# A change to a kernel

A Trainium2 kernel in raw Bass. Each change is traced through the code before it is run; then its result is given, and at the end why.

## The inputs

From the reference program:

~~~python
kernel_name = 'mk_hybrid_d1_jaxref_r8_ea57d9'
~~~

The reference program's inputs, by name, type and shape:

~~~text
L0_attn_a_x: float32 [4, 512, 128]
L0_attn_a_log_Lam_real: float32 [64]
L0_attn_a_Lam_imag: float32 [64]
L0_attn_a_B_real: float32 [64, 128]
L0_attn_a_B_imag: float32 [64, 128]
L0_attn_a_C_real: float32 [128, 64]
L0_attn_a_C_imag: float32 [128, 64]
L0_attn_a_D: float32 [128]
L0_attn_a_log_dt: float32 [1]
L0_attn_a_W_out: float32 [128, 128]
L0_attn_a_b_out: float32 [128]
L0_attn_b_Wq: float32 [128, 1024]
L0_attn_b_Wk: float32 [128, 1024]
L0_attn_b_Wv: float32 [128, 1024]
L0_attn_b_Wo: float32 [1024, 128]
L0_attn_b_rel_bias_table: float32 [32, 16]
L0_ffn_router_w: float32 [8, 128]
L0_ffn_w_gate: float32 [8, 128, 256]
L0_ffn_w_up: float32 [8, 128, 256]
L0_ffn_w_down: float32 [8, 256, 128]
~~~

## The kernel

This version passes the check below. Parts that the changes do not touch are left out, as marked.

~~~python
import math
from contextlib import ExitStack
import concourse.bass as bass
from concourse import mybir
import numpy as np
F32 = mybir.dt.float32
F32R = mybir.dt.float32r
U32 = mybir.dt.uint32
ACT = mybir.ActivationFunctionType
ALU = mybir.AluOpType
P = 128
BANK = 512
# ... lines 13 to 24 left out
def build(nc, t, out):
    B, S, D = t["x"].shape
    N = t["ssm_cols"].shape[0] // 2
    E, _, FH = t["w_gate"].shape
    NB, H = t["table"].shape
    DK = t["Wv"].shape[1] // H
    TILES = B * S // P
    QT = S // P
    CH = TILES // QT
    PAIRS = H // 2
    STEPS = H * QT
    MT = FH // P
# ... lines 37 to 45 left out
    with ExitStack() as ctx:
# ... lines 47 to 50 left out
        psum = ctx.enter_context(nc.psum_tensor("psum", [P, 8, BANK], F32))
        bank = [psum[:, i, :] for i in range(8)]
# ... lines 53 to 56 left out
        ident = sb("ident", [P, P])
# ... lines 58 to 111 left out
        def expert_buffers(k, hid_hi, hid_lo, hid, silu, y_sum, w_hi, w_lo, w_raw, routing, gate_all):
            n = TILES * E
            return {
# ... lines 115 to 123 left out
                "logits": place(routing, f"logits{k}", [P, TILES, E]),
                "top": place(routing + n, f"top{k}", [P, TILES, E]),
                "topi": place(routing + 2 * n, f"topi{k}", [P, TILES, E], U32),
                "pick": place(routing + 3 * n, f"pick{k}", [P, 2, TILES, E]),
                "gates": place(routing + 5 * n, f"gates{k}", [P, TILES, E]),
# ... lines 129 to 133 left out
        R = lambda kb: REST + kb * KB
        IN_BAND = lambda kb: BAND_AT + kb * KB
        MEM = [
            expert_buffers(0, hid_hi=R(0), hid_lo=R(8), hid=R(16), silu=R(32), y_sum=R(36),
                           w_hi=[R(44), R(47), R(84)], w_lo=[R(50), R(53), R(41)], w_raw=R(56), routing=R(62),
                           gate_all=R(68)),
            expert_buffers(1, hid_hi=QK_AT, hid_lo=QK_AT + H * P, hid=IN_BAND(40), silu=WV_AT, y_sum=R(0),
                           w_hi=[IN_BAND(6), IN_BAND(9), R(68)], w_lo=[IN_BAND(12), IN_BAND(15), R(71)],
# ... lines 142 to 151 left out
        gates_dram = [nc.dram_tensor(f"gates_{k}", (TILES, E, P), F32, kind="Internal").ap() for k in range(2)]
        bias_dram = nc.dram_tensor("bias_rows", (H, 2 * BANK), F32, kind="Internal").ap()
        x_in = [sem(f"x_in{c}") for c in range(CH)]
# ... lines 155 to 182 left out
        m_o = sem("m_o")
        m_x = sem("m_x")
        def ln_sems(k):
            return {n: sem(f"ln{k}_{n}") for n in ("dve", "rs", "xn", "t", "hi", "lo")}
# ... lines 187 to 193 stand in the diff
        MOE = [moe_sems(k) for k in range(2)]
        a_p = sem("a_p")
        a_ph = sem("a_ph")
        a_pl = sem("a_pl")
# ... lines 198 to 212 left out
        s_out = sem("s_out")
# ... lines 214 to 230 left out
        def ln_start(dve, k, c0, c1):
            tiles = slice(c0 * QT, c1 * QT)
            ln_link(dve, k, nc.vector.tensor_scalar(var[:, tiles], mv[:, tiles, 1], LN_EPS, None, ALU.add))
            ln_link(dve, k, nc.vector.tensor_scalar(rstd[:, tiles].bitcast(U32), var[:, tiles].bitcast(U32), -0.5,
                                                    RSQRT_START, ALU.mult, ALU.add))
        def ln_newton(dve, k, c0, c1):
            tiles = slice(c0 * QT, c1 * QT)
# ... lines 238 to 240 left out
            ln_link(dve, k, nc.vector.scalar_tensor_tensor(out=rstd[:, tiles], in0=newt[:, tiles], scalar=1.5,
                                                           in1=rstd[:, tiles], op0=ALU.add, op1=ALU.mult))
# ... lines 243 to 246 left out
        def ln_shift(dve, k, c0, c1):
            tiles = slice(c0 * QT, c1 * QT)
# ... lines 249 to 255 left out
        def ln_norm(dve, k, n0, n1):
            for n in range(n0, n1):
                last = nc.vector.tensor_scalar(xn[:, n, :], x[:, n, :], mv[:, n, 0:1], rstd[:, n:n + 1],
                                               ALU.subtract, ALU.mult)
# ... lines 260 to 267 left out
        def ln_turn(pe, k, c, home):
            pe.wait_ge(LN[k]["xn"], c + 1)
            for j in range(QT):
                last = nc.tensor.transpose(bank[home][:, j * P:(j + 1) * P], xn[:, c * QT + j, :], ident[:, :])
            last.then_inc(LN[k]["t"], 1)
        def ln_whole(act, k, c, home):
            act.wait_ge(LN[k]["t"], c + 1)
            nc.scalar.copy(xf[:, c * BANK:(c + 1) * BANK], bank[home][:, :]).then_inc(LN[k]["hi"], 1)
        def ln_high(act, k, c, home):
            act.wait_ge(LN[k]["t"], c + 1)
            nc.scalar.copy(xh[:, c * BANK:(c + 1) * BANK], bank[home][:, :]).then_inc(LN[k]["hi"], 1)
        def ln_low(dve, k, c, home):
            dve.wait_ge(LN[k]["hi"], c + 1)
            sl = slice(c * BANK, (c + 1) * BANK)
            nc.vector.tensor_tensor(xl[:, sl], bank[home][:, :], xh[:, sl].bitcast(F32),
                                    ALU.subtract).then_inc(LN[k]["lo"], 1)
# ... lines 284 to 290 stand in the diff
        def of_pair(i, pair):
            return [(2 * i + odd, c) for odd, c in pair]
        LATER = of_pair(2, BY_EXPERT) + of_pair(3, PAIRWISE)
        ORDER = [of_pair(0, BY_CHUNK) + of_pair(1, BY_EXPERT) + LATER, LAST_CHUNK_LATE + LATER]
        assert HALF == 4 and all(len(set(o)) == len(o) == STEPS_K for o in ORDER)
        FIRST = [[min(s for s in range(STEPS_K) if o[s][0] == e) for e in range(E)] for o in ORDER]
        LAST = [[max(s for s in range(STEPS_K) if o[s][0] == e) for e in range(E)] for o in ORDER]
        W_BUFS = 3
        DEEP = 4
        GATES_STEP = 6
        PIECES = [(0, FH), (FH, 2 * FH), (2 * FH, EW)]
        SPLIT_AT = [[None, None, 4, 7, 10, 14, 17, 20], [None, None, 3, 9, 12, 15, 18, 21]]
        def splits(k, s):
            return [(e, s - SPLIT_AT[k][e]) for e in range(2, E) if 0 <= s - SPLIT_AT[k][e] < 3]
# ... lines 305 to 307 left out
        def route_logits(pe, k, c, home):
            pe.wait_ge(LN[2 * k + 1]["lo"], c + 1)
            pe.wait_ge(s_rw, 1)
            for j in range(QT):
                tok = slice((c * QT + j) * P, (c * QT + j + 1) * P)
                dst, both = bank[home][:, j * 2 * E:(j + 1) * 2 * E], rw[:, :, :].rearrange("p r e -> p (r e)")
# ... lines 314 to 316 left out
        def route_turn(pe, k, part):
            c0, c1 = ROUTED[k][part]
            pe.wait_ge(MOE[k]["gt_in"], part + 1)
            nc.tensor.transpose(bank[TURN_BANK[k][part]][0:(c1 - c0) * QT * E, 0:P],
                                MEM[k]["gates"][:, c0 * QT:c1 * QT, :].rearrange("p n e -> p (n e)"),
                                ident[:, :]).then_inc(MOE[k]["gt_t"], 1)
        def route_spread(pe, k, c):
            q = MOE[k]
            part = [c0 <= c < c1 for c0, c1 in ROUTED[k]].index(True)
            pe.wait_ge(q["gt_in"], part + 1)
            if TURN_BANK[k][part] == 4 + c:
                pe.wait_ge(q["gt_c"], part + 1)
            for j in range(QT):
                n = c * QT + j
                last = nc.tensor.transpose(bank[4 + c][:, j * P:(j + 1) * P],
                                           MEM[k]["gates"][:, n, 0:1].to_broadcast([P, P]), ident[:, :])
            last.then_inc(q["gb"], 1)
        def route_exp(act, k, part):
            c0, c1 = ROUTED[k][part]
            act.wait_ge(MOE[k]["rt"], ROUTE_LINKS * part + 2)
            sl = slice(c0 * QT, c1 * QT)
            nc.scalar.activation(MEM[k]["gw"][:, sl, :], MEM[k]["top"][:, sl, 0:2], ACT.Exp,
                                 scale=-1.0).then_inc(MOE[k]["ex"], 1)
        def gates_copy(act, k, part):
            c0, c1 = ROUTED[k][part]
            rows = (c1 - c0) * QT * E
            act.wait_ge(MOE[k]["gt_t"], part + 1)
            nc.scalar.copy(MEM[k]["gatesT"][0:rows, part, :],
                           bank[TURN_BANK[k][part]][0:rows, 0:P]).then_inc(MOE[k]["gt_c"], 1)
# ... lines 346 to 351 left out
        def route_sum(dve, k, c, home):
            dve.wait_ge(MOE[k]["lg"], c + 1)
            part = [c0 <= c < c1 for c0, c1 in ROUTED[k]].index(True)
            src = bank[home][:, 0:QT * 2 * E].rearrange("p (n r e) -> p n e r", n=QT, r=2)
            last = nc.vector.tensor_reduce(MEM[k]["logits"][:, c * QT:(c + 1) * QT, :], src, mybir.AxisListType.X,
                                           ALU.add)
# ... lines 358 to 361 left out
        def route_max(dve, k, part):
            m, (c0, c1) = MEM[k], ROUTED[k][part]
# ... lines 364 to 366 left out
        def route_index(dve, k, part, c0, c1):
            m = MEM[k]
# ... lines 369 to 372 left out
        def route_weights(dve, k, part):
            m, (c0, c1) = MEM[k], ROUTED[k][part]
            tiles, sl = (c1 - c0) * QT, slice(c0 * QT, c1 * QT)
            gw, gsum = m["gw"][:, sl, :], m["gsum"][:, sl, :]
            link = lambda ins: route_link(dve, k, part, ins)
            link(nc.vector.tensor_copy(m["topf"][:, sl, :], m["topi"][:, sl, 0:2]))
            dve.wait_ge(MOE[k]["ex"], part + 1)
            link(nc.vector.tensor_scalar(gw, gw, 1.0, None, ALU.add))
            link(nc.vector.reciprocal(gw, gw))
            link(nc.vector.tensor_tensor(gsum, gw[:, :, 0:1], gw[:, :, 1:2], ALU.add))
            link(nc.vector.tensor_scalar(gsum, gsum, GATE_EPS, None, ALU.add))
            link(nc.vector.reciprocal(gsum, gsum))
            link(nc.vector.tensor_tensor(gw, gw, gsum.to_broadcast([P, tiles, 2]), ALU.mult))
        def route_pick(dve, k, part):
            m, (c0, c1) = MEM[k], ROUTED[k][part]
            tiles, sl = (c1 - c0) * QT, slice(c0 * QT, c1 * QT)
            pick = [m["pick"][:, r, sl] for r in range(2)]
            iota_all = iota8[:, :].unsqueeze(1).to_broadcast([P, tiles, E])
            for r in range(2):
                last = nc.vector.tensor_tensor(pick[r], iota_all, m["topf"][:, sl, r:r + 1].to_broadcast([P, tiles, E]),
                                               ALU.is_equal)
            route_link(dve, k, part, last)
            for r in range(2):
                last = nc.vector.tensor_tensor(pick[r], pick[r], m["gw"][:, sl, r:r + 1].to_broadcast([P, tiles, E]),
                                               ALU.mult)
            route_link(dve, k, part, last)
            nc.vector.tensor_tensor(m["gates"][:, sl, :], pick[0], pick[1], ALU.add).then_inc(MOE[k]["gt_in"], 1)
            assert route_done[k][part] == ROUTE_LINKS
        def weights_of(k, e):
            return MEM[k]["w_hi"][e % W_BUFS], MEM[k]["w_lo"][e % W_BUFS]
        def gate_up(pe, k, s, half):
            q, (e, c) = MOE[k], ORDER[k][s]
            w_hi, w_lo = weights_of(k, e)
            tok = slice(c * BANK, (c + 1) * BANK)
            if half == 0 and s == FIRST[k][e]:
                pe.wait_ge(q["wu"], e + 1)
            if half == 0 and e == 0:
                pe.wait_ge(LN[2 * k + 1]["lo"], c + 1)
            if s > 0:
                pe.wait_ge(q["mul"], 2 * s - 1 + half)
            for w, name in ((0, "g"), (1, "u")):
                col = slice(w * FH + half * P, w * FH + (half + 1) * P)
                three(pe, bank[2 * half + w][:, :], w_hi[:, col], w_lo[:, col], xh[:, tok],
                      xl[:, tok]).then_inc(q[name], 1)
# ... lines 417 to 423 stand in the diff
                col = slice(2 * FH + h * D, 2 * FH + (h + 1) * D)
                hh, hl = m["hid_hi"][:, s % 2, h, :], m["hid_lo"][:, s % 2, h, :]
                for n, (w, r) in enumerate(((w_hi, hh), (w_hi, hl), (w_lo, hh))):
                    last = nc.tensor.matmul(bank[4 + c][:, :], w[:, col], r, start=(e == 0 and h == n == 0),
                                            stop=(h == MT - 1 and n == 2), skip_group_check=True)
            last.then_inc(q["d"], 1)
        def expert_step(pe, k, s):
            gate_up(pe, k, s, 0)
            down(pe, k, s - LAG)
            gate_up(pe, k, s, 1)
        def sums_turn(pe, k, c):
            pe.wait_ge(MOE[k]["y"], c + 1)
            for n in range(QT):
                last = nc.tensor.transpose(bank[4 + c][:, n * P:(n + 1) * P], MEM[k]["y_sum"][:, c, n * P:(n + 1) * P],
                                           ident[:, :])
# ... lines 439 to 445 stand in the diff
            expert_step(pe, k, END + 5)
            expert_step(pe, k, END + 6)
            sums_turn(pe, k, 1)
            gate_up(pe, k, END + 7, 0)
            down(pe, k, END + 5)
# ... lines 451 to 456 stand in the diff
            if s > 0:
                act.wait_ge(q["mul"], 2 * s - 1 + half)
            nc.scalar.activation(MEM[k]["silu"][:, half, :], bank[2 * half][:, :], ACT.Silu).then_inc(q["sg"], 1)
        def high_of(act, k, s, half):
            q, m = MOE[k], MEM[k]
            act.wait_ge(q["gm"], 2 * s + half + 1)
            if s >= 2:
                act.wait_ge(q["d"], s - 1)
            nc.scalar.copy(m["hid_hi"][:, s % 2, half, :], m["hid"][:, s % DEEP, half, :]).then_inc(q["hi"], 1)
        def weight_high(act, k, e, piece):
            q, m = MOE[k], MEM[k]
            lo, hi = PIECES[piece]
# ... lines 469 to 474 left out
            nc.scalar.copy(weights_of(k, e)[0][:, lo:hi], m["w_raw"][:, e % 2, lo:hi]).then_inc(q["sp"], 1)
        def scalar_step(act, k, s):
            silu_of(act, k, s, 0)
            high_of(act, k, s - 1, 1)
            silu_of(act, k, s, 1)
            high_of(act, k, s, 0)
            for e, piece in splits(k, s):
                weight_high(act, k, e, piece)
        def sums(act, k, c):
# ... lines 484 to 490 stand in the diff
            scalar_step(act, k, END + 5)
            sums(act, k, 1)
            scalar_step(act, k, END + 6)
            if k == 0:
                ln_apply(act, 2, 0, 0)
            silu_of(act, k, END + 7, 0)
# ... lines 497 to 504 stand in the diff
            dve.wait_ge(q["u"], 2 * s + half + 1)
            if s >= DEEP:
                dve.wait_ge(q["hl"], 2 * (s - DEEP) + half + 1)
            nc.vector.tensor_tensor(m["hid"][:, s % DEEP, half, :], m["silu"][:, half, :], bank[2 * half + 1][:, :],
                                    ALU.mult).then_inc(q["mul"], 1)
        def products(dve, k, s):
            for half in range(MT):
                product(dve, k, s, half)
        def spread(k, e, c):
            return e == 0 and c in IN_PSUM[k]
        def gated(dve, k, s, half):
            q, m, (e, c) = MOE[k], MEM[k], ORDER[k][s]
            if spread(k, e, c):
                gate = bank[4 + c][:, :]
                dve.wait_ge(q["gb"], IN_PSUM[k].index(c) + 1)
            else:
                gate = m["gate_all"][:, e % 2, c * BANK:(c + 1) * BANK]
                dve.wait_ge(q["bc"][e % 2][c], 16 * (e // 2 + (0 if spread(k, e % 2, c) else 1)))
            dve.wait_ge(q["mul"], 2 * s + half + 1)
            buf = m["hid"][:, s % DEEP, half, :]
            nc.vector.tensor_tensor(buf, buf, gate, ALU.mult).then_inc(q["gm"], 1)
        def gateds(dve, k, s):
            for half in range(MT):
                gated(dve, k, s, half)
        def vector_step(dve, k, s):
            for half in range(MT):
                product(dve, k, s, half)
                gated(dve, k, s, half)
        def add_sums(dve, k, c):
            dve.wait_ge(MOE[k]["yt"], c + 1)
            xc = x[:, c * QT:(c + 1) * QT, :].rearrange("p n d -> p (n d)")
            nc.vector.tensor_tensor(xc, bank[4 + c][:, :], xc, ALU.add).then_inc(MOE[k]["acc"], 1)
        def experts_vector(dve, k):
            for s in range(8, END + 5):
                vector_step(dve, k, s)
            add_sums(dve, k, 0)
            if k == 0:
                dve.wait_ge(MOE[0]["acc"], 1)
                ln_stats(dve, 2, 0, 1)
            if k == 0:
                product(dve, 0, END + 5, 0)
                ln_moments(dve, 2, 0, 1)
                gated(dve, 0, END + 5, 0)
                ln_start(dve, 2, 0, 1)
                product(dve, 0, END + 5, 1)
                ln_newton(dve, 2, 0, 1)
                gated(dve, 0, END + 5, 1)
                ln_newton(dve, 2, 0, 1)
                product(dve, 0, END + 6, 0)
                ln_newton(dve, 2, 0, 1)
                ln_shift(dve, 2, 0, 1)
                gated(dve, 0, END + 6, 0)
                product(dve, 0, END + 6, 1)
# ... lines 558 to 571 stand in the diff
                sp.wait_ge(q["wd"], e - 1)
            ld = q["ld0"] if e % 2 == 0 else q["ld1"]
            sp.dma_start(w_raw[:, e % 2, 0:FH], t["w_gate"][e]).then_inc(ld, 16)
            sp.dma_start(w_raw[:, e % 2, FH:2 * FH], t["w_up"][e]).then_inc(ld, 16)
            sp.dma_start(w_raw[:, e % 2, 2 * FH:EW].rearrange("p (m d) -> p m d", m=MT),
                         t["w_down"][e].rearrange("(m p) d -> p m d", p=P)).then_inc(ld, 16)
        def load_gates(sp, k, e, c):
            tiles = slice(c * QT, (c + 1) * QT)
            rows = gates_dram[k][tiles, e:e + 1, :].rearrange("n e p -> e n p")
            sp.dma_start(MEM[k]["gate_all"][:, e % 2, c * BANK:(c + 1) * BANK].rearrange("q (n p) -> q n p", n=QT),
                         rows.to_broadcast([P, QT, P])).then_inc(MOE[k]["bc"][e % 2][c], 16)
        def store_gates(sp, k, part):
            c0, c1 = ROUTED[k][part]
            sp.wait_ge(MOE[k]["gt_c"], part + 1)
            sp.dma_start(gates_dram[k][c0 * QT:c1 * QT].rearrange("n e p -> (n e) p"),
                         MEM[k]["gatesT"][0:(c1 - c0) * QT * E, part, :]).then_inc(MOE[k]["gd"], 16)
            sp.wait_ge(MOE[k]["gd"], 16 * part + 16)
# ... lines 589 to 594 left out
        def experts_sync(sp, k):
            q = MOE[k]
            for s in range(STEPS_K):
                e, c = ORDER[k][s]
                if k == 1 and s == GATES_STEP:
                    first_gates(sp, 1, 1)
                if e + 2 < E:
                    sp.wait_ge(q["gm"], 2 * s + 2)
                    load_gates(sp, k, e + 2, c)
                for after in range(2, E - 2):
                    if s == SPLIT_AT[k][after] + 2:
                        load_weights(sp, k, after + 2)
        def weight_low(pool, k, e, piece):
            q, m = MOE[k], MEM[k]
            lo, hi = PIECES[piece]
            w_hi, w_lo = weights_of(k, e)
            pool.wait_ge(q["sp"], 3 * e + piece + 1)
            last = nc.gpsimd.tensor_tensor(w_lo[:, lo:hi], m["w_raw"][:, e % 2, lo:hi], w_hi[:, lo:hi].bitcast(F32),
                                           ALU.subtract)
            if piece:
                last.then_inc(q["wu" if piece == 1 else "wd"], 1)
        def low_of(pool, k, s, half):
            q, m = MOE[k], MEM[k]
            pool.wait_ge(q["hi"], 2 * s + half + 1)
            if s >= 2:
                pool.wait_ge(q["d"], s - 1)
            nc.gpsimd.tensor_tensor(m["hid_lo"][:, s % 2, half, :], m["hid"][:, s % DEEP, half, :],
                                    m["hid_hi"][:, s % 2, half, :].bitcast(F32), ALU.subtract).then_inc(q["hl"], 1)
        def experts_pool(pool, k):
            for s in range(STEPS_K):
# ... lines 625 to 630 stand in the diff
        EARLY_BANK = {"q": 5, "k": 4, 0: 2, 1: 3, 2: 4, 3: 5}
        LAST_B = SLOTS - PAIRS * QT
        WEIGHTS_AT, GATES_AT = LAST_B + 16, LAST_B + 24
        HIGH_AT = LAST_B + 20
# ... lines 635 to 670 left out
        def at_tensor(pe):
            def job_bank_free(n):
# ... lines 673 to 675 left out
                if before < 0:
                    pe.wait_ge(MOE[0]["acc"], CH)
# ... lines 678 to 690 left out
                elif what == "g":
                    pe.wait_ge(MOE[1]["gt_c"], 1)
# ... lines 693 to 699 left out
            def values(b, half, kt, home):
                pe.wait_ge(LN[2]["lo"], b + 1)
                tok, col = slice(b * S + kt * P, b * S + (kt + 1) * P), slice(half * BANK, (half + 1) * BANK)
                three(pe, bank[home][:, :], xh[:, tok], xl[:, tok], wvh[:, col], wvl[:, col]).then_inc(a_vp, 1)
# ... lines 704 to 764 left out
            def pv(n):
# ... lines 766 to 775 left out
                for h in range(2):
                    col = slice((2 * g + h) * DK, (2 * g + h + 1) * DK)
# ... lines 778 to 782 left out
            def enter():
                pe.wait_ge(MOE[0]["acc"], 2)
                project_in("q", 0, EARLY_BANK["q"])
                project_in("k", 0, EARLY_BANK["k"])
                pe.wait_ge(MOE[0]["mul"], 2 * STEPS_K)
# ... lines 788 to 791 left out
                down(pe, 0, STEPS_K - 1)
                sums_turn(pe, 0, 2)
# ... lines 794 to 796 left out
                sums_turn(pe, 0, 3)
# ... lines 798 to 813 left out
            def leave():
                part = lambda s, half: gate_up(pe, 1, s, half)
# ... lines 816 to 833 left out
                down(pe, 1, 0)
# ... lines 835 to 837 left out
                down(pe, 1, 1)
                part(3, 1)
                part(4, 0)
                pe.wait_ge(a_o, B * PAIRS)
                down(pe, 1, 2)
# ... lines 843 to 852 stand in the diff
            def reciprocals(n):
                dve.wait_ge(a_e, 2 * n + 2)
                nc.vector.reciprocal(inv[:, n % PROBS, :], total[:, n % PROBS, :]).then_inc(a_r, 1)
            def biased(n, h):
# ... lines 857 to 862 left out
                nc.vector.tensor_tensor_reduce(out=prob[:, buf, h, :], in0=bank[scores_home(n) + h][:, :], in1=row_bias,
                                               scale=-1.0, scalar=NEG_START, op0=ALU.add, op1=ALU.min,
# ... lines 865 to 871 left out
            def low(what, u, home):
                i = "qk".index(what)
                dve.wait_ge(a_ph, proj_count(what, u))
                nc.vector.tensor_tensor(qkl[u % 2][:, i, :], bank[home][:, :], qkh[u % 2][:, i, :].bitcast(F32),
                                        ALU.subtract).then_inc(a_pl, 1)
# ... lines 877 to 879 left out
            def residual(b, half):
                dve.wait_ge(a_wo, part_count(b, half))
                xb = x[:, b * QT:(b + 1) * QT, :].rearrange("p n d -> p (n d)")
                nc.vector.tensor_tensor(xb, bank[JOB_BANK][:, :], xb, ALU.add).then_inc(a_x, 1)
            def finish_job(n):
# ... lines 885 to 891 left out
                elif what == "t":
                    ln_low(dve, *of, JOB_BANK)
# ... lines 894 to 897 left out
            def layer_norms(n):
                b, r = n // (PAIRS * QT), n % (PAIRS * QT)
                if b == 0:
                    if 1 <= r <= 3:
                        ln_stats(dve, 2, r, r + 1)
                    if r == 4:
                        ln_moments(dve, 2, 1, CH)
                    if r == 5:
                        ln_start(dve, 2, 1, CH)
                    if 6 <= r <= 8:
                        ln_newton(dve, 2, 1, CH)
# ... lines 909 to 932 left out
            def enter():
# ... lines 934 to 938 left out
                add_sums(dve, 0, 2)
# ... lines 940 to 942 left out
                add_sums(dve, 0, 3)
                dve.wait_ge(MOE[0]["acc"], CH)
# ... lines 945 to 968 left out
            def leave():
                vector_step(dve, 1, 0)
                vector_step(dve, 1, 1)
# ... lines 972 to 974 left out
                product(dve, 1, 2, 0)
                ln_moments(dve, 3, 3, 4)
                gated(dve, 1, 2, 0)
                ln_start(dve, 3, 3, 4)
                product(dve, 1, 2, 1)
                ln_newton(dve, 3, 3, 4)
                gated(dve, 1, 2, 1)
                ln_newton(dve, 3, 3, 4)
                product(dve, 1, 3, 0)
                ln_newton(dve, 3, 3, 4)
                ln_shift(dve, 3, 3, 4)
                gated(dve, 1, 3, 0)
                product(dve, 1, 3, 1)
                gated(dve, 1, 3, 1)
                vector_step(dve, 1, 4)
                product(dve, 1, 5, 0)
                gated(dve, 1, 5, 0)
                ln_low(dve, 3, 3, JOB_BANK)
                product(dve, 1, 5, 1)
                gated(dve, 1, 5, 1)
                product(dve, 1, 6, 0)
                gated(dve, 1, 6, 0)
                route_sum(dve, 1, 3, JOB_BANK)
                route_max(dve, 1, 1)
# ... lines 999 to 1010 stand in the diff
                i = "qk".index(what)
                act.wait_ge(a_p, proj_count(what, u))
                nc.scalar.copy(qkh[u % 2][:, i, :], bank[home][:, :]).then_inc(a_ph, 1)
            def exponentials(n, h):
# ... lines 1015 to 1018 left out
            def evacuate(n):
                u, qt = n // QT, n % QT
                act.wait_ge(a_t, 2 * n + 1)
                nc.scalar.copy(probT[:, u % 2, 0, :, qt * P:(qt + 1) * P],
                               bank[turned_home(n)][:, :].rearrange("p (k q) -> p k q", k=QT)).then_inc(a_ea, 1)
            def pair_out(u):
                act.wait_ge(a_pv, QT * u + QT)
                nc.scalar.copy(oT[:, u % O_SLOTS, :], bank[PV_BANK][:, :]).then_inc(a_o, 1)
            def value(b, half, kt, home):
                act.wait_ge(a_vp, 8 * b + 4 * half + kt + 1)
                nc.scalar.copy(v[:, kt, half * BANK:(half + 1) * BANK], bank[home][:, :]).then_inc(a_va, 1)
# ... lines 1030 to 1041 left out
            def enter():
                high("q", 0, EARLY_BANK["q"])
                high_of(act, 0, STEPS_K - 1, 1)
                high("k", 0, EARLY_BANK["k"])
                sums(act, 0, 2)
                exponentials(0, 0)
                exponentials(0, 1)
                sums(act, 0, 3)
# ... lines 1050 to 1072 left out
            def leave():
# ... lines 1074 to 1076 left out
                silu_of(act, 1, 0, 0)
                silu_of(act, 1, 0, 1)
                high_of(act, 1, 0, 0)
# ... lines 1080 to 1085 left out
                ln_high(act, 3, 3, JOB_BANK)
                scalar_step(act, 1, 5)
                silu_of(act, 1, 6, 0)
                high_of(act, 1, 5, 1)
                silu_of(act, 1, 6, 1)
# ... lines 1091 to 1097 stand in the diff
                buf = n % PROBS
                pool.wait_ge(a_r, n + 1)
                for h in range(2):
                    nc.gpsimd.tensor_scalar(prob[:, buf, h, :], prob[:, buf, h, :], inv[:, buf, h:h + 1], 1.0,
                                            ALU.mult, ALU.mult).then_inc(a_n, 1)
# ... lines 1103 to 1106 left out
        def _(sp):
            xt = t["x"].rearrange("b (n p) d -> p (b n) d", p=P)
            ot = out.rearrange("b (n p) d -> p (b n) d", p=P)
# ... lines 1110 to 1115 left out
            sp.dma_start(ident[:, :], t["ident"]).then_inc(ld_ident, 16)
# ... lines 1117 to 1127 left out
            sp.dma_start(iota8[:, :], t["iota8"][0:1, :].to_broadcast([P, E])).then_inc(ld_late, 16)
# ... lines 1129 to 1136 left out
            sp.wait_ge(m_o, CH)
# ... lines 1138 to 1140 left out
                sp.dma_start(band[:, h, :], shifted).then_inc(ld_band, 16)
            sp.wait_ge(a_m, 2 * WEIGHTS_AT)
            for e in range(4):
                load_weights(sp, 1, e)
# ... lines 1145 to 1154 stand in the diff
                tok = slice(b * S, (b + 1) * S)
                pe.wait_ge(LN[0]["hi"], b + 1)
                if b >= 2:
                    pe.wait_ge(m_z, 3 * (b - 2) + 1)
# ... lines 1159 to 1161 left out
            def ssm_skip(b):
                nc.tensor.matmul(bank[4 + b][:, :], ones[0:1, :], bo[0:1, :].unsqueeze(1).to_broadcast([1, QT, D]),
                                 start=True, stop=False, skip_group_check=True)
                for n in range(QT):
                    xtok = slice((b * QT + n) * P, (b * QT + n + 1) * P)
                    nc.tensor.matmul(bank[4 + b][:, n * P:(n + 1) * P], xf[:, xtok], wd[:, :], start=False, stop=False,
                                     skip_group_check=True)
            def ssm_out(b):
                pe.wait_ge(m_zt, b + 1)
                for n in range(QT):
                    dst, tok = bank[4 + b][:, n * P:(n + 1) * P], slice(n * P, (n + 1) * P)
                    for r in range(2):
                        last = nc.tensor.matmul(dst, zt[:, b % 2, r, tok], mcs[:, r, :], start=False,
                                                stop=(n == QT - 1 and r == 1), skip_group_check=True)
                last.then_inc(m_o, 1)
            def qk_weights(g):
                w = wqT if g < 2 else wkT
                for j in range(4):
                    last = nc.tensor.transpose(bank[A_BANK[g]][:, j * P:(j + 1) * P], w[:, 4 * (g % 2) + j, :],
                                               ident[:, :])
# ... lines 1182 to 1188 left out
            for r in range(2):
                last = nc.tensor.matmul(bank[3][:, r * D:(r + 1) * D], wcT[:, r, :], woT, start=True, stop=True)
# ... lines 1191 to 1205 left out
            for c in (2, 3):
                pe.wait_ge(LN[0]["hi"], c - 1)
# ... lines 1208 to 1211 left out
            pe.wait_ge(LN[0]["hi"], 4)
# ... lines 1213 to 1223 left out
            step = lambda s: [gate_up(pe, 0, s, half) for half in range(2)]
# ... lines 1225 to 1236 left out
            pe.wait_ge(MOE[0]["gt_c"], 1)
# ... lines 1238 to 1241 left out
            gate_up(pe, 0, 4, 0)
            down(pe, 0, 0)
            gate_up(pe, 0, 4, 1)
            down(pe, 0, 1)
            gate_up(pe, 0, 5, 0)
            down(pe, 0, 2)
            gate_up(pe, 0, 5, 1)
            route_spread(pe, 0, 2)
            route_turn(pe, 0, 1)
            gate_up(pe, 0, 6, 0)
            route_spread(pe, 0, 3)
            gate_up(pe, 0, 6, 1)
            down(pe, 0, 3)
            gate_up(pe, 0, 7, 0)
            down(pe, 0, 4)
            gate_up(pe, 0, 7, 1)
            down(pe, 0, 5)
            turn_in, enter, steady, leave = at_tensor(pe)
            experts_tensor(pe, 0, turn_in)
            enter()
            steady()
# ... lines 1263 to 1270 stand in the diff
            nc.scalar.activation(cols[:, 0:1], lam[:, 2:3], ACT.Exp).then_inc(s_act, 1)
            nc.scalar.activation(cols[:, 1:2], lam[:, 0:1], ACT.Exp).then_inc(s_act, 1)
            act.wait_ge(s_dve, 3)
            nc.scalar.activation(cols[:, 4:5], cols[:, 3:4], ACT.Exp).then_inc(s_act, 1)
            nc.scalar.activation(cols[:, 14:15], lam[:, 1:2], ACT.Sin, scale=0.0)
            act.wait_ge(ld_par, 16)
            nc.scalar.copy(wcT[:, 0, 0:N], c_src[:, 0, :])
# ... lines 1278 to 1281 left out
            nc.scalar.copy(mcs[:, :, :].rearrange("p r d -> p (r d)"), bank[3][:, 0:2 * D]).then_inc(s_mcs, 1)
            def qk_copy(g):
                act.wait_ge(s_tp, 1 + g)
                heads = slice(4 * g, 4 * g + 4)
                src = bank[A_BANK[g]][:, :].rearrange("p (h d) -> p h d", h=4)
                nc.scalar.copy(ah[:, heads, :], src)
                nc.scalar.copy(af[:, heads, :], src).then_inc(s_ev, 1)
# ... lines 1289 to 1310 left out
            nc.scalar.copy(wvh[:, :], wv[:, :]).then_inc(s_ah, 1)
            silu = lambda s: [silu_of(act, 0, s, half) for half in range(2)]
            cast = lambda s: [high_of(act, 0, s, half) for half in range(2)]
# ... lines 1314 to 1321 left out
            for r in range(2):
                act.wait_ge(s_tp, 5 + r)
                nc.scalar.copy(bias_row[:, r * BANK:(r + 1) * BANK], bank[6 + r][0:H, :]).then_inc(s_ev, 1)
# ... lines 1325 to 1338 left out
            silu_of(act, 0, 6, 0)
            cast(4)
            weight_high(act, 0, 2, 0)
            silu_of(act, 0, 6, 1)
            cast(5)
            weight_high(act, 0, 2, 1)
            silu_of(act, 0, 7, 0)
            cast(6)
            weight_high(act, 0, 2, 2)
            silu_of(act, 0, 7, 1)
            high_of(act, 0, 7, 0)
            weight_high(act, 0, 3, 0)
            enter, steady, leave = at_scalar(act)
            experts_scalar(act, 0)
            enter()
            steady()
# ... lines 1355 to 1362 stand in the diff
            pool.wait_ge(ld_par, 16)
            pool.wait_ge(s_dve, 4)
            dt, neg_dt = cols[:, 0:1], cols[:, 9:10]
            nc.gpsimd.tensor_tensor(bT[:, 0, :], b_src[:, 0, :], dt.to_broadcast([P, P]), ALU.mult)
            nc.gpsimd.tensor_tensor(bT[:, 1, 0:N], b_src[:, 1, 0:N], dt.to_broadcast([P, N]), ALU.mult)
            nc.gpsimd.tensor_tensor(bT[:, 1, N:P], b_src[:, 1, N:P], neg_dt.to_broadcast([P, N]), ALU.mult)
            nc.gpsimd.tensor_tensor(wd[:, :], woT, lam[:, 3:4].to_broadcast([P, D]), ALU.mult)
            pool.wait_ge(s_pool, 1)
            nc.gpsimd.tensor_tensor(rw[:, 0, :], rwT, ones[:, 0:1].to_broadcast([P, E]), ALU.mult).then_inc(s_bt, 1)
            pool.wait_ge(s_bt, 1)
            nc.gpsimd.tensor_tensor(rw[:, 1, :], rwT, rw[:, 0, :].bitcast(F32), ALU.subtract).then_inc(s_rw, 1)
            def qk_low(half):
                pool.wait_ge(s_ev, 2 + 2 * half)
                heads = slice(half * H // 2, (half + 1) * H // 2)
                nc.gpsimd.tensor_tensor(al[:, heads, :], af[:, heads, :], ah[:, heads, :].bitcast(F32),
                                        ALU.subtract).then_inc(s_al, 1)
# ... lines 1379 to 1385 left out
            nc.gpsimd.tensor_tensor(wvl[:, :], wv[:, :], wvh[:, :].bitcast(F32), ALU.subtract).then_inc(s_al, 1)
# ... lines 1387 to 1390 left out
        def _(dve):
# ... lines 1392 to 1397 left out
            col = lambda i: cols[:, i:i + 1]
            nc.vector.memset(cols[:, 15:16], math.pi / 2)
            dve.wait_ge(s_act, 2)
            link(nc.vector.tensor_tensor(col(THETA), lam[:, 1:2], col(DT), ALU.mult))
            link(nc.vector.tensor_tensor(col(3), col(1), col(DT), ALU.mult))
            link(nc.vector.tensor_scalar(col(3), col(3), -1.0, None, ALU.mult))
            link(nc.vector.tensor_scalar(col(NEG_DT), col(DT), -1.0, None, ALU.mult))
            link(nc.vector.tensor_scalar(col(TMP), col(THETA), 1 / TWO_PI, MAGIC, ALU.mult, ALU.add))
            link(nc.vector.tensor_scalar(col(TMP), col(TMP), -MAGIC, None, ALU.add))
            link(nc.vector.tensor_copy(col(REST_), col(THETA)))
            for part in (TWO_PI_1, TWO_PI_2, TWO_PI_3):
                link(nc.vector.scalar_tensor_tensor(out=col(REST_), in0=col(TMP), scalar=-part, in1=col(REST_),
                                                    op0=ALU.mult, op1=ALU.add))
            link(nc.vector.tensor_scalar(col(TURNS), col(REST_), 1 / TWO_PI, GRID, ALU.mult, ALU.add))
            link(nc.vector.tensor_scalar(col(TURNS), col(TURNS), -GRID, None, ALU.add))
            for part in (TWO_PI_1, TWO_PI_2, TWO_PI_3):
                link(nc.vector.scalar_tensor_tensor(out=col(REST_), in0=col(TURNS), scalar=-part, in1=col(REST_),
                                                    op0=ALU.mult, op1=ALU.add))
            link(nc.vector.tensor_scalar(col(FINE), col(REST_), 1 / TWO_PI, None, ALU.mult))
# ... lines 1417 to 1422 left out
            link(nc.vector.tensor_scalar(ang, times, col(TURNS), None, ALU.mult))
            link(nc.vector.tensor_scalar(rnd, ang, MAGIC, -MAGIC, ALU.add, ALU.add))
            link(nc.vector.tensor_tensor(ang, ang, rnd, ALU.subtract))
            link(nc.vector.scalar_tensor_tensor(out=ang, in0=times, scalar=col(FINE), in1=ang, op0=ALU.mult,
# ... lines 1427 to 1433 left out
            def states(b):
# ... lines 1435 to 1439 left out
                nc.vector.tensor_tensor(ut[:, 0, :], ut[:, 0, :], ut[:, 1, :], ALU.add).then_inc(m_z, 1)
                dve.wait_ge(m_z, 3 * b + 2)
                nc.vector.tensor_tensor_scan(z[:, b % 2, :], col(M).to_broadcast([P, S]), ut[:, 0, :], 0.0, ALU.mult,
                                             ALU.add).then_inc(m_z, 1)
# ... lines 1444 to 1448 left out
            def residual(b):
                dve.wait_ge(m_o, b + 1)
                xb = x[:, b * QT:(b + 1) * QT, :].rearrange("p n d -> p (n d)")
                nc.vector.tensor_tensor(xb, bank[4 + b][:, :], xb, ALU.add).then_inc(m_x, 1)
# ... lines 1453 to 1460 left out
            ln_low(dve, 1, 0, 4)
            ln_low(dve, 1, 1, 5)
# ... lines 1463 to 1475 left out
            route_weights(dve, 0, 0)
            dve.wait_ge(ld_late, 32)
            route_pick(dve, 0, 0)
            products(dve, 0, 2)
            gateds(dve, 0, 0)
            ln_low(dve, 1, 2, 6)
            ln_low(dve, 1, 3, 7)
# ... lines 1483 to 1491 left out
            route_weights(dve, 0, 1)
            route_pick(dve, 0, 1)
# ... lines 1494 to 1498 left out
            vector_step(dve, 0, 7)
            enter, steady, leave = at_vector(dve)
            experts_vector(dve, 0)
            enter()
# ... lines 1503 to 1510 stand in the diff
}
def bucket_onehot(seq, buckets, max_distance=128):
    d = seq - 1 - np.arange(2 * seq - 1)
    half, exact = buckets // 2, buckets // 4
# ... lines 1515 to 1521 left out
def kernel(**inputs):
# ... lines 1523 to 1528 left out
    ssm = {n: np.asarray(inputs["L0_attn_a_" + n]) for n in
           ("log_Lam_real", "Lam_imag", "B_real", "B_imag", "C_real", "C_imag", "D", "log_dt", "W_out", "b_out")}
    twice = lambda a: np.concatenate([a, a])
    arrays["ssm_cols"] = np.stack([twice(ssm["log_Lam_real"]), twice(ssm["Lam_imag"]), np.repeat(ssm["log_dt"], P),
                                   ssm["D"]], axis=1)
# ... lines 1534 to 1537 left out
    arrays["ident"] = np.eye(P, dtype=np.float32)
# ... lines 1539 to 1549 left out
~~~

## The check

Each version is built for the chip and then run in the instruction-level simulator with its race detector on. The run must end, and the outputs must be finite and agree with the reference within bounds. A version can fail by a data race, a semaphore race, a deadlock, NaN or inf, wrong values, a read of memory that it has not written, or a refusal by the build. The simulator fills memory that was never written with NaN and refuses most reads of bytes that still belong to an earlier tile.

## Change 1, to the kernel above

~~~diff
--- before.py
+++ after.py
@@ -187,7 +187,7 @@
         LN = [ln_sems(k) for k in range(4)]
         def moe_sems(k):
             names = ("lg", "lc", "rt", "ex", "ld0", "ld1", "sp", "wu", "wd", "g", "u", "sg", "mul", "gm", "hi", "hl", "d",
-                     "acc", "gt_in", "gt_t", "gt_c", "gd", "gb", "y", "yt")
+                     "acc", "gt_in", "gt_t", "gt_c", "gd", "gb", "y", "yt", "hd", "ya")
             q = {n: sem(f"moe{k}_{n}") for n in names}
             q["bc"] = [[sem(f"moe{k}_bc{par}{c}") for c in range(CH)] for par in range(2)]
             return q
@@ -284,7 +284,7 @@
         LAG = 2
         STEPS_K = CH * E
         BY_CHUNK = [(0, 0), (0, 1), (1, 0), (1, 1), (0, 2), (0, 3), (1, 2), (1, 3)]
-        LAST_CHUNK_LATE = [(0, 0), (0, 1), (1, 0), (1, 1), (0, 2), (1, 2), (2, 0), (2, 1), (0, 3), (1, 3), (2, 2), (2, 3),
+        LAST_CHUNK_LATE = [(0, 0), (0, 1), (1, 0), (1, 1), (0, 2), (1, 2), (2, 0), (2, 1), (0, 3), (2, 2), (1, 3), (2, 3),
                            (3, 0), (3, 1), (3, 2), (3, 3)]
         PAIRWISE = [(0, 0), (1, 0), (0, 1), (1, 1), (0, 2), (1, 2), (0, 3), (1, 3)]
         BY_EXPERT = [(0, 0), (0, 1), (0, 2), (0, 3), (1, 0), (1, 1), (1, 2), (1, 3)]
@@ -417,7 +417,11 @@
         def down(pe, k, s):
             q, m, (e, c) = MOE[k], MEM[k], ORDER[k][s]
             w_hi, w_lo = weights_of(k, e)
-            pe.wait_ge(q["hl"], 2 * s + 2)
+            if k == 1 and s == STEPS_K - 2:
+                pe.wait_ge(q["hl"], 2 * s + 1)
+                pe.wait_ge(q["hd"], 1)
+            else:
+                pe.wait_ge(q["hl"], 2 * s + 2)
             if s == FIRST[k][e]:
                 pe.wait_ge(q["wd"], e + 1)
             for h in range(MT):
@@ -439,7 +443,7 @@
             last.then_inc(MOE[k]["yt"], 1)
         END = STEPS_K - 8
         def experts_tensor(pe, k, turn_in):
-            for s in range(8, END + 4):
+            for s in range(8 + k, END + 4):
                 expert_step(pe, k, s)
             expert_step(pe, k, END + 4)
             sums_turn(pe, k, 0)
@@ -451,6 +455,30 @@
             turn_in()
             gate_up(pe, k, END + 7, 1)
             down(pe, k, END + 6)
+        def last_down(pe):
+            q, m, s = MOE[1], MEM[1], STEPS_K - 1
+            e, c = ORDER[1][s]
+            w_hi, w_lo = weights_of(1, e)
+            assert (e, c) == (E - 1, CH - 1)
+            for h in range(MT):
+                col = slice(2 * FH + h * D, 2 * FH + (h + 1) * D)
+                hh, hl = m["hid_hi"][:, s % 2, h, :], m["hid_lo"][:, s % 2, h, :]
+                for n, (w, r) in enumerate(((w_hi, hh), (w_lo, hh), (w_hi, hl))):
+                    if n == 0:
+                        pe.wait_ge(q["hi"], 2 * s + h + 1)
+                    if n == 2:
+                        pe.wait_ge(q["hd"], h + 2)
+                    last = nc.tensor.matmul(bank[4 + c][:, :], w[:, col], r, start=False,
+                                            stop=(h == MT - 1 and n == 2), skip_group_check=True)
+            last.then_inc(q["d"], 1)
+        def last_turn(pe):
+            c = CH - 1
+            for part in range(2):
+                pe.wait_ge(MOE[1]["ya"], part + 1)
+                for n in (2 * part, 2 * part + 1):
+                    last = nc.tensor.transpose(bank[part][:, (n % 2) * P:(n % 2 + 1) * P],
+                                               MEM[1]["y_sum"][:, c, n * P:(n + 1) * P], ident[:, :])
+                last.then_inc(MOE[1]["yt"], 1)
         def silu_of(act, k, s, half):
             q = MOE[k]
             act.wait_ge(q["g"], 2 * s + half + 1)
@@ -484,7 +512,7 @@
             act.wait_ge(MOE[k]["d"], 2 * c + 26)
             nc.scalar.copy(MEM[k]["y_sum"][:, c, :], bank[4 + c][:, :]).then_inc(MOE[k]["y"], 1)
         def experts_scalar(act, k):
-            for s in range(8, END + 4):
+            for s in range(8 + k, END + 4):
                 scalar_step(act, k, s)
             sums(act, k, 0)
             scalar_step(act, k, END + 4)
@@ -497,8 +525,16 @@
             high_of(act, k, END + 6, 1)
             if k == 0:
                 ln_high(act, 2, 0, 4)
+            else:
+                sums(act, k, 2)
             silu_of(act, k, END + 7, 1)
             high_of(act, k, END + 7, 0)
+        def last_sums(act):
+            c = CH - 1
+            act.wait_ge(MOE[1]["d"], STEPS_K)
+            for part in range(2):
+                cols_ = slice(2 * P * part, 2 * P * (part + 1))
+                nc.scalar.copy(MEM[1]["y_sum"][:, c, cols_], bank[4 + c][:, cols_]).then_inc(MOE[1]["ya"], 1)
         def product(dve, k, s, half):
             q, m = MOE[k], MEM[k]
             dve.wait_ge(q["sg"], 2 * s + half + 1)
@@ -558,14 +594,39 @@
                 gated(dve, 0, END + 6, 1)
             else:
                 vector_step(dve, k, END + 5)
-                vector_step(dve, k, END + 6)
+                product(dve, 1, END + 6, 0)
+                gated(dve, 1, END + 6, 0)
+                product(dve, 1, END + 6, 1)
+                gated(dve, 1, END + 6, 1)
+                product(dve, 1, END + 7, 0)
+                gated(dve, 1, END + 7, 0)
+                last_low(dve, END + 6, 1)
+                product(dve, 1, END + 7, 1)
+                gated(dve, 1, END + 7, 1)
+                last_low(dve, END + 7, 0)
+                add_sums(dve, 1, 1)
+                last_low(dve, END + 7, 1)
+                add_sums(dve, 1, 2)
+                for part in range(2):
+                    last_add(dve, part)
+                return
             add_sums(dve, k, 1)
             product(dve, k, END + 7, 0)
             gated(dve, k, END + 7, 0)
-            if k == 0:
-                ln_low(dve, 2, 0, 4)
+            ln_low(dve, 2, 0, 4)
             product(dve, k, END + 7, 1)
             gated(dve, k, END + 7, 1)
+        def last_low(dve, s, half):
+            q, m = MOE[1], MEM[1]
+            dve.wait_ge(q["hi"], 2 * s + half + 1)
+            dve.wait_ge(q["d"], s - 1)
+            nc.vector.tensor_tensor(m["hid_lo"][:, s % 2, half, :], m["hid"][:, s % DEEP, half, :],
+                                    m["hid_hi"][:, s % 2, half, :].bitcast(F32), ALU.subtract).then_inc(q["hd"], 1)
+        def last_add(dve, part):
+            dve.wait_ge(MOE[1]["yt"], CH + part)
+            n = (CH - 1) * QT + 2 * part
+            xc = x[:, n:n + 2, :].rearrange("p n d -> p (n d)")
+            nc.vector.tensor_tensor(xc, bank[part][:, 0:2 * P], xc, ALU.add).then_inc(MOE[1]["acc"], 1)
         def load_weights(sp, k, e):
             q, w_raw = MOE[k], MEM[k]["w_raw"]
             if e >= 2:
@@ -625,6 +686,8 @@
                 low_of(pool, k, s, 0)
                 for e, piece in splits(k, s):
                     weight_low(pool, k, e, piece)
+                if k == 1 and s == STEPS_K - 2:
+                    return
                 low_of(pool, k, s, 1)
         A_BANK = [6, 7, 6, 7]
         PV_BANK, JOB_BANK = 6, 7
@@ -843,10 +906,15 @@
                 part(4, 1)
                 ln_turn(pe, 3, 3, JOB_BANK)
                 expert_step(pe, 1, 5)
+                gate_up(pe, 1, 6, 0)
+                down(pe, 1, 4)
                 route_logits(pe, 1, 3, JOB_BANK)
-                expert_step(pe, 1, 6)
+                gate_up(pe, 1, 6, 1)
                 expert_step(pe, 1, 7)
+                gate_up(pe, 1, 8, 0)
+                down(pe, 1, 6)
                 route_turn(pe, 1, 1)
+                gate_up(pe, 1, 8, 1)
                 route_spread(pe, 1, 3)
             return turn_in, enter, steady, leave
         def at_vector(dve):
@@ -999,12 +1067,12 @@
                 product(dve, 1, 6, 1)
                 gated(dve, 1, 6, 1)
                 route_index(dve, 1, 1, 3, 4)
+                route_weights(dve, 1, 1)
                 product(dve, 1, 7, 0)
                 gated(dve, 1, 7, 0)
-                route_weights(dve, 1, 1)
+                route_pick(dve, 1, 1)
                 product(dve, 1, 7, 1)
                 gated(dve, 1, 7, 1)
-                route_pick(dve, 1, 1)
             return enter, steady, leave
         def at_scalar(act):
             def high(what, u, home):
@@ -1091,7 +1159,11 @@
                 route_exp(act, 1, 1)
                 high_of(act, 1, 6, 0)
                 scalar_step(act, 1, 7)
+                silu_of(act, 1, 8, 0)
+                high_of(act, 1, 7, 1)
                 gates_copy(act, 1, 1)
+                silu_of(act, 1, 8, 1)
+                high_of(act, 1, 8, 0)
             return enter, steady, leave
         def at_pool(pool):
             for n in range(SLOTS):
@@ -1145,10 +1217,14 @@
             sp.wait_ge(a_m, 2 * GATES_AT)
             first_gates(sp, 1, 0)
             experts_sync(sp, 1)
-            for c in range(CH):
+            for c in range(CH - 1):
                 sp.wait_ge(MOE[1]["acc"], c + 1)
                 sp.dma_start(ot[:, c * QT:(c + 1) * QT, :], x[:, c * QT:(c + 1) * QT, :]).then_inc(s_out, 16)
-            sp.wait_ge(s_out, 16 * CH)
+            for part in range(2):
+                two = slice((CH - 1) * QT + 2 * part, (CH - 1) * QT + 2 * part + 2)
+                sp.wait_ge(MOE[1]["acc"], CH + part)
+                sp.dma_start(ot[:, two, :], x[:, two, :]).then_inc(s_out, 16)
+            sp.wait_ge(s_out, 16 * (CH + 1))
         @block.tensor
         def _(pe):
             def ssm_in(b):
@@ -1263,8 +1339,8 @@
             leave()
             experts_tensor(pe, 1, lambda: None)
             sums_turn(pe, 1, 2)
-            down(pe, 1, STEPS_K - 1)
-            sums_turn(pe, 1, 3)
+            last_down(pe)
+            last_turn(pe)
         @block.scalar
         def _(act):
             act.wait_ge(ld_lam, 16)
@@ -1355,8 +1431,7 @@
             leave()
             experts_scalar(act, 1)
             high_of(act, 1, STEPS_K - 1, 1)
-            for c in (2, 3):
-                sums(act, 1, c)
+            last_sums(act)
         @block.gpsimd
         def _(pool):
             nc.gpsimd.memset(ones[:, :], 1.0).then_inc(s_pool, 1)
@@ -1503,8 +1578,6 @@
             steady()
             leave()
             experts_vector(dve, 1)
-            for c in (2, 3):
-                add_sums(dve, 1, c)
 _NAMES = {
     "x": "L0_attn_a_x", "Wv": "L0_attn_b_Wv", "Wo": "L0_attn_b_Wo", "table": "L0_attn_b_rel_bias_table",
     "w_gate": "L0_ffn_w_gate", "w_up": "L0_ffn_w_up", "w_down": "L0_ffn_w_down",
~~~

### Trace

1. Hunks in order.
- moe_sems: new semaphores `hd`, `ya`.
- LAST_CHUNK_LATE: swaps (1,3) and (2,2) at k=1 steps 9 and 10; touches FIRST, LAST, `bc`, `gate_all`.
- down: for k=1, s=30 waits `hl`>=61 and `hd`>=1.
- experts_tensor: k=1 loop starts at 9.
- last_down, last_turn: bank 7, banks 0 and 1, `hi`, `hd`, `ya`, `yt`.
- experts_scalar: loop starts at 9; `sums(act,1,2)` moved earlier; last_sums copies bank 7 in halves.
- experts_vector: new k=1 tail with last_low, add_sums 1 and 2, last_add.
- experts_pool: returns after low_of(30,0).
- Tensor leave: step 6 split round route_logits, step 8 moved in round route_turn and route_spread.
- Vector leave: route_weights and route_pick earlier.
- Scalar leave: step 8 moved in round gates_copy.
- Sync: five stores, `s_out` 80.
- Ends of tensor, scalar, vector blocks: old tails removed.

2. Sizes: E=8 (SPLIT_AT), CH=4, STEPS_K=32, END=24, MT=2, QT=4. JOB_BANK=7, which is also bank[4+3].

3. New k=1 order: s0-7 (0,0),(0,1),(1,0),(1,1),(0,2),(1,2),(2,0),(2,1); s8 (0,3), s9 (2,2), s10 (1,3), s11 (2,3), s12-15 expert 3. The set is unchanged, so the assert holds. FIRST is unchanged; LAST[1][1] moves from 9 to 10.

4. Does the gate load for (2,2) still precede its use? experts_sync loads (e+2,c) after `gm`>=2s+2 at step (e,c): (2,2) after s4, used at s9. (2,3) after s8, used s11; (3,3) after s10, used s15. Per `gate_all` slot the experts still come in rising order, so the `bc` counts hold.

5. Does the later last use of expert 1 collide with expert 4's weights? W_BUFS=3, so expert 4 overwrites buffer 1. SPLIT_AT[1][4]=12: piece 0 is copied at the end of scalar_step(12), after high_of(12,0), whose `act.wait_ge(q["d"], s - 1)` gives `d`>=11, so down(10) has finished. Pool's weight_low waits on `sp` behind that copy. The margin is zero but the buffer is covered. weight_high's own waits (lines 469-474) are left out.

6. Scalar step 8 is spelled out without splits. splits(1,8): expert 2 covers s=3..5, expert 3 s=9..11, so nothing is dropped. The vector loop still starts at 8, so each step is issued once per engine.

7. Step 8 in leave. PE: gate_up(8,0), down(6), route_turn, gate_up(8,1), route_spread(1,3). gate_up(8,0) waits `mul`>=15, product(7,0). route_turn waits `gt_in`>=2; route_pick now sits after gated(7,0), needing only route_exp, which follows silu(6,1) on ACT. gate_up(8,1) waits `mul`>=16. ACT: silu(8,0), high_of(7,1) (`gm`>=16), gates_copy (`gt_t`>=2), silu(8,1), high_of(8,0) (`gm`>=17). gated(8,0) needs the gate of (0,3): `gb` from route_spread, which needs at most `gt_c`>=2 from gates_copy, already issued; no cycle on that path. IN_PSUM and TURN_BANK are left out. If route_turn targeted banks 0-3 the passing version would have had the same neighbours without waits; the unseen constants decide and are not guessed.

8. Bank 7 sequence: ln_turn, ln_high, ln_low, route_logits (waits LN[3] `lo`>=4), route_sum, route_turn (after `gt_in`, which follows route_sum on DVE), gates_copy, route_spread, gated(8,·), down(8) with start=True, waiting `hl`>=18, which chains through `hi` and `gm`. Moving route_logits after down(4) leaves each link intact; route_sum precedes product(6,1) on DVE, and gate_up(6,1) waits only `mul`>=12, product(5,1).

9. Counts in the tail. Pool increments `hl` 2·30+1=61 times; down(30) waits 61 plus `hd`>=1 from last_low(30,1). product's `hl` waits: s=31 needs 2·27+half+1<=56, reachable. `hd` has DVE as sole producer: 1,2,3 for (30,1),(31,0),(31,1); last_down waits h+2 = 2,3. Matches.

10. last_low hazards. It reads `hid_hi` after `hi`>=2s+half+1, which also implies `gm` for that `hid`. It overwrites `hid_lo[:, s%2]` after `d`>=s-1, so down(s-2) has finished: 29 covers down(28), 30 covers down(29). Pool's last write is slot 0 half 0, a different region from last_low(30,1). `hid_lo`'s declaration is left out; ln_low already writes a low part from DVE by the same subtraction.

11. Deadlock in the tail? PE: gate_up(31,0), down(29), gate_up(31,1), down(30), sums_turn(2), last_down, last_turn. ACT: silu(31,0), high_of(30,1), sums(2), silu(31,1), high_of(31,0), high_of(31,1), last_sums. sums(2) waits `d`>=2·2+26=30, down(29), step (7,2), the last into bank 6; down(29) needs `hl`>=60 only. DVE: product(31,0) releases nothing PE lacks; gate_up(31,1) waits `mul`>=62, product(30,1). last_low(30,1) needs `hi`>=62 and `d`>=29, both earlier. product(31,1) needs silu(31,1), behind sums(2), satisfied. last_low(31,0) needs `hi`>=63, from gated(31,0). add_sums(1) needs `yt`>=2, done before gate_up(31,0). add_sums(2) needs `yt`>=3: sums_turn(2) follows down(30), which needs only `hd`>=1. Every wait is met by an earlier item.

12. Does sums(2) overwrite live data? k=1 has `y_sum=R(0)`, the place of k=0's `hid_hi`, long finished; chunk 2 is its own slice. The copy now happens slightly earlier than before, still deep into k=1. Bank 6 is read after `d`>=30 and rewritten by sums_turn after `y`>=3.

13. last_down accumulation. All matmuls use start=False into bank 7; bits were set from down(8) on, and no start=True matmul or transpose hits bank 7 afterwards, since the turns use banks 4, 5, 6, 0, 1. The three products are the same, reordered. `wd` for expert 7 was waited at FIRST[1][7]=25. `hid_hi` slot 1 is waited by `hi`>=63, 64. The Trainium skill ("TensorE: Matmul & The Clock Gate") states that matmuls complete in program order, so `d`=32 marks the full sum.

14. last_sums reads bank 7 after `d`>=32; only ACT touches it then. `ya` counts 1, 2 against last_turn's waits part+1.

15. last_turn writes banks 0 and 1. Earlier readers: bank 0 by silu(31,0), bank 1 by product(31,0). last_down waited `hi`>=63: high_of(31,0) needs `gm`>=63, gated(31,0) needs `mul`>=63, product(31,0) needs `sg`>=63. Both readers have completed. last_add(0) reads bank 0 while PE writes bank 1, separate banks, as the Trainium skill ("PSUM — Partial Sum Buffer") requires.

16. `yt`: sums_turn gives 1-3, last_turn 4, 5; last_add waits CH+part = 4, 5. `acc`: 1-3 from add_sums 0-2 in order, then 4, 5; SP waits 1,2,3,4,5. Tiles n=12,13 and 14,15: part 1 transposes y_sum columns 256-511 into bank 1 columns 0-255, added to x tiles 14, 15. Five DMAs give `s_out` 80, waited only in full. x chunk 3's earlier writers lie far back on DVE behind many waits.

17. Removed blocks: old down(31) waited `hl`>=64, replaced by `hi` and `hd`; old sums(3), sums_turn(3), add_sums(3) are replaced by the `ya`, `yt`, `acc` chain. Four new semaphores (`hd` and `ya`, for each k) are small against the 256 on the core, of which some are reserved; the total cannot be formed.

18. No fault follows from the printed lines. The riskiest new access is last_turn's write into banks 0 and 1, closed by `pe.wait_ge(q["hi"], 2 * s + h + 1)` in last_down; next is expert 4's copy over expert 1's weights, closed by `d`>=11 in high_of(12,0). Residual risk lies in the unseen TURN_BANK, IN_PSUM and weight_high waits. The forecast is a pass.

Verdict before the run: it passes the check (chance of passing: 80 in 100).

### Result

The version passed the check. It also gave the right result on a Trainium2 chip.

## Why change 1 passed

A near version failed with a data race:

~~~text
PsumBankConflict: PSUM bank conflict (core 0): Activation READ(psum) and the earlier DVE READ(psum) both use PSUM bank 7, partitions 0-31, and nothing orders them: the earlier instruction is DVE instruction #1567 and engine Activation is only synchronized with DVE instructions through #1565.
Prior Instruction I-11508 : DVE TensorCopy wait:S[moe1_d]>=32 out=[dt.float32@y_sum1_set+1792:[[2048, 128], [1, 256]]] in=[dt.float32@psum_set+3840:[[4096, 128], [1, 256]]]  update:S[moe1_yb]++1
Current Instruction I-7573 : ACT TensorCopy wait:S[moe1_d]>=32 out=[dt.float32@y_sum1_set+1536:[[2048, 128], [1, 256]]] in=[dt.float32@psum_set+3584:[[4096, 128], [1, 256]]]  update:S[moe1_ya]++1
~~~

From that version to this one:

~~~diff
--- before.py
+++ after.py
@@ -188,5 +188,5 @@
         def moe_sems(k):
             names = ("lg", "lc", "rt", "ex", "ld0", "ld1", "sp", "wu", "wd", "g", "u", "sg", "mul", "gm", "hi", "hl", "d",
-                     "acc", "gt_in", "gt_t", "gt_c", "gd", "gb", "y", "yt", "hd", "ya", "yb")
+                     "acc", "gt_in", "gt_t", "gt_c", "gd", "gb", "y", "yt", "hd", "ya")
             q = {n: sem(f"moe{k}_{n}") for n in names}
             q["bc"] = [[sem(f"moe{k}_bc{par}{c}") for c in range(CH)] for par in range(2)]
@@ -475,5 +475,5 @@
             c = CH - 1
             for part in range(2):
-                pe.wait_ge(MOE[1]["ya"] if part == 0 else MOE[1]["yb"], 1)
+                pe.wait_ge(MOE[1]["ya"], part + 1)
                 for n in (2 * part, 2 * part + 1):
                     last = nc.tensor.transpose(bank[part][:, (n % 2) * P:(n % 2 + 1) * P],
@@ -533,5 +533,7 @@
             c = CH - 1
             act.wait_ge(MOE[1]["d"], STEPS_K)
-            nc.scalar.copy(MEM[1]["y_sum"][:, c, 0:2 * P], bank[4 + c][:, 0:2 * P]).then_inc(MOE[1]["ya"], 1)
+            for part in range(2):
+                cols_ = slice(2 * P * part, 2 * P * (part + 1))
+                nc.scalar.copy(MEM[1]["y_sum"][:, c, cols_], bank[4 + c][:, cols_]).then_inc(MOE[1]["ya"], 1)
         def product(dve, k, s, half):
             q, m = MOE[k], MEM[k]
@@ -606,5 +608,4 @@
                 last_low(dve, END + 7, 1)
                 add_sums(dve, 1, 2)
-                last_copy(dve)
                 for part in range(2):
                     last_add(dve, part)
@@ -622,9 +623,4 @@
             nc.vector.tensor_tensor(m["hid_lo"][:, s % 2, half, :], m["hid"][:, s % DEEP, half, :],
                                     m["hid_hi"][:, s % 2, half, :].bitcast(F32), ALU.subtract).then_inc(q["hd"], 1)
-        def last_copy(dve):
-            c = CH - 1
-            dve.wait_ge(MOE[1]["d"], STEPS_K)
-            nc.vector.tensor_copy(MEM[1]["y_sum"][:, c, 2 * P:4 * P], bank[4 + c][:, 2 * P:4 * P]).then_inc(
-                MOE[1]["yb"], 1)
         def last_add(dve, part):
             dve.wait_ge(MOE[1]["yt"], CH + part)
~~~

The most fragile place is the final evacuation of bank 7 (`bank[4 + c]`, c = 3). `last_sums` waits `act.wait_ge(MOE[1]["d"], STEPS_K)`, the increment on the last matmul of `last_down`. It then issues both halves as `nc.scalar.copy` inside `for part in range(2)`, so only ScalarE reads that bank. `last_turn` takes the halves by `pe.wait_ge(MOE[1]["ya"], part + 1)` and writes banks 0 and 1, not bank 7.

The near version gave columns `2 * P:4 * P` to VectorE in `last_copy`. The message names that pair: I-11508 (DVE, `psum_set+3840` = 7·512 + 256) and I-7573 (ACT, `psum_set+3584` = 7·512). Each waits only on `moe1_d`>=32, so both are released together and nothing orders them.

The rule comes from the Trainium skill, "PSUM — Partial Sum Buffer": two engines on one bank and quadrant collide, even read against read and on disjoint columns, with status 1004 and mostly wrong data. The message agrees. No chip run of the near version is shown.

The passing kernel also reads one bank from two engines, in `ln_high` and `ln_low`. There `dve.wait_ge(LN[k]["hi"], c + 1)` orders them.

The trace in hindsight. Step 14 decided it ("only ACT touches it then"), though step 18 ranked other accesses as riskier.

Step 5, "The margin is zero", is false. Piece 0, copied at step 12, is read by `gate_up(10, ·)`. `down(10)` reads piece 2, copied at step 14 after `d`>=13, two counts above the 11 needed.

Step 11, "down(30), which needs only `hd`>=1", is false: it also waits `hl`>=61, which Pool reaches.

Step 7, "the same neighbours without waits", is false. Before the change `route_turn` stood between `gate_up(7, 1)` and `route_spread`, and the `gt_in` it waits for came after `gated(7, 1)`. Now it stands between `down(6)` and `gate_up(8, 1)`, and `gt_in` comes after `gated(7, 0)`.

Steps 5, 7, 8 and 10 rested on left-out lines: the `weight_high` waits, `TURN_BANK`, `IN_PSUM` and the `hid_lo` declaration. Step 8 assumed `route_turn` uses bank 7. The checker's pass settles that none raised a fault; the chip run gave the right result.

To carry over. When a PSUM evacuation is split into column halves to shorten a tail, check that both halves of one bank and quadrant are read by the same engine or chained by a semaphore. A shared wait on the producer does not order two reading engines.
